# First trip of the expert-weight splitting loop written out ahead of the runtime loop on the sync, scalar and vector engines

A Trainium2 kernel in raw Bass, reviewed for correctness before it was run.

## The reference

~~~python
import numpy as np
import jax
import jax.numpy as jnp
def _softmax(x, axis=-1):
    return jax.nn.softmax(x, axis=axis)
def _gelu(x):
    return jax.nn.gelu(x, approximate=True)
def _silu(x):
    return jax.nn.silu(x)
def _sigmoid(x):
    return jax.nn.sigmoid(x)
def _layernorm(x, axis=-1, eps=1e-05):
    m = jnp.mean(x, axis=axis, keepdims=True)
    v = jnp.var(x, axis=axis, keepdims=True)
    return (x - m) / jnp.sqrt(v + eps)
def _scatter_add(tgt, idx, src, axis=0):
    return tgt.at[idx].add(src)
def _segment_sum(src, seg, n):
    return jax.ops.segment_sum(src, seg, n)
kernel_name = 'mk_decoder_postln_d1_seqx_r4_5d1401'
def setup_inputs(seed: int=0):
    np.random.seed(seed)
    _w = jnp.asarray
    def _rec_inputs():
        import jax
        import jax.numpy as jnp
        _rk = jax.random.key(seed)
        x = -0.0002928 + 1 * jax.random.normal(jax.random.fold_in(_rk, 1), (32, 112, 256), jnp.float32)
        _lenS = 112 - jax.random.randint(jax.random.fold_in(_rk, 7), (32,), 0, max(1, 112 // 4) + 1, jnp.int32)
        _lenS2 = 375 - jax.random.randint(jax.random.fold_in(_rk, 8), (32,), 0, max(1, 375 // 4) + 1, jnp.int32)
        _ctx_1024P = jax.random.normal(jax.random.fold_in(_rk, 11), (32, 16, 256), jnp.float32)
        _ctx_1024c = jax.random.dirichlet(jax.random.fold_in(_rk, 511), 0.3 * jnp.ones((16,), jnp.float32), (32, 375))
        _ctx_1024t = jnp.einsum('bsk,bkd->bsd', _ctx_1024c, _ctx_1024P)
        _ctx_1024t = _ctx_1024t * jax.lax.rsqrt(jnp.mean(jnp.square(_ctx_1024t)) + 1e-12) * 0.953939
        ctx_1024 = -1.39393e-06 + 0.999914 * (_ctx_1024t + 0.3 * jax.random.normal(jax.random.fold_in(_rk, 611), (32, 375, 256), jnp.float32))
        return (x, ctx_1024)
    x, ctx_1024 = _rec_inputs()
    def _L0_attn_setup():
        import jax, jax.numpy as jnp
        import numpy as np
        DIM = 256
        HEADS = 16
        HEAD_DIM = DIM // HEADS
        B, N = (2, 512)
        SCALE = 1.0 / np.float32(np.sqrt(DIM))
        def _split_heads(t):
            b, n, _ = t.shape
            return jnp.moveaxis(t.reshape(b, n, HEADS, HEAD_DIM), 2, 0)
        key = jax.random.key(seed)
        ks = jax.random.split(key, 9)
        s = 0.02
        return {'x': jax.random.normal(ks[0], (B, N, DIM), dtype=jnp.float32), 'Wq': jax.random.normal(ks[1], (DIM, DIM), dtype=jnp.float32) * s, 'bq': jax.random.normal(ks[2], (DIM,), dtype=jnp.float32) * s, 'Wk': jax.random.normal(ks[3], (DIM, DIM), dtype=jnp.float32) * s, 'bk': jax.random.normal(ks[4], (DIM,), dtype=jnp.float32) * s, 'Wv': jax.random.normal(ks[5], (DIM, DIM), dtype=jnp.float32) * s, 'bv': jax.random.normal(ks[6], (DIM,), dtype=jnp.float32) * s, 'Wo': jax.random.normal(ks[7], (DIM, DIM), dtype=jnp.float32) * s, 'bo': jax.random.normal(ks[8], (DIM,), dtype=jnp.float32) * s}
    _L0_attn_all = _L0_attn_setup()
    _L0_attn_in = {k: v for k, v in _L0_attn_all.items() if k in ('Wq', 'bq', 'Wk', 'bk', 'Wv', 'bv', 'Wo', 'bo')}
    del _L0_attn_all
    def _L0_xattn_setup():
        import jax, jax.numpy as jnp
        import numpy as np
        import math
        EMBED_DIM = 256
        NUM_HEADS = 16
        HEAD_DIM = EMBED_DIM // NUM_HEADS
        SUB_HEAD_DIM = HEAD_DIM // 2
        SCALING = 1.0 / math.sqrt(SUB_HEAD_DIM)
        LAMBDA_INIT = 0.8 - 0.6 * math.exp(-0.3 * 0)
        key = jax.random.key(seed)
        ks = jax.random.split(key, 10)
        B, T, D = (2, 512, EMBED_DIM)
        xav = math.sqrt(6.0 / (D + D))
        return {'query': jax.random.normal(ks[0], (B, T, D), jnp.float32), 'key': jax.random.normal(ks[1], (B, T, D), jnp.float32), 'value': jax.random.normal(ks[2], (B, T, D), jnp.float32), 'in_proj_weight': jax.random.uniform(ks[3], (3 * D, D), jnp.float32, -xav, xav), 'in_proj_bias': jnp.zeros((3 * D,), jnp.float32), 'out_proj_weight': jax.random.uniform(ks[4], (D, D), jnp.float32, -xav, xav), 'out_proj_bias': jnp.zeros((D,), jnp.float32), 'lambda_q1': 0.1 * jax.random.normal(ks[5], (SUB_HEAD_DIM,), jnp.float32), 'lambda_k1': 0.1 * jax.random.normal(ks[6], (SUB_HEAD_DIM,), jnp.float32), 'lambda_q2': 0.1 * jax.random.normal(ks[7], (SUB_HEAD_DIM,), jnp.float32), 'lambda_k2': 0.1 * jax.random.normal(ks[8], (SUB_HEAD_DIM,), jnp.float32)}
    _L0_xattn_all = _L0_xattn_setup()
    _L0_xattn_in = {k: v for k, v in _L0_xattn_all.items() if k in ('in_proj_weight', 'in_proj_bias', 'out_proj_weight', 'out_proj_bias', 'lambda_q1', 'lambda_k1', 'lambda_q2', 'lambda_k2')}
    del _L0_xattn_all
    def _L0_ffn_setup():
        import jax, jax.numpy as jnp
        import numpy as np
        B, S, H = (4, 512, 256)
        F = 1024
        E = 8
        JITTER_EPS = 0.01
        def _sparse_mixer_top2(scores, jitter_eps):
            vals, idx = jax.lax.top_k(scores, 2)
            neg_inf = -jnp.inf
            m1 = vals[:, :1]
            factor1 = jnp.maximum(jnp.abs(scores), m1)
            mask1 = (m1 - scores) / factor1 > 2 * jitter_eps
            p1 = jax.nn.softmax(jnp.where(mask1, neg_inf, scores), axis=-1)
            mult1 = jnp.take_along_axis(p1, idx[:, :1], axis=-1)[:, 0]
            m2 = vals[:, 1:2]
            factor2 = jnp.maximum(jnp.abs(scores), m2)
            mask2 = (m2 - scores) / factor2 > 2 * jitter_eps
            top1_onehot = jnp.arange(scores.shape[-1])[None, :] == idx[:, :1]
            s2 = jnp.where(top1_onehot, neg_inf, scores)
            p2 = jax.nn.softmax(jnp.where(mask2, neg_inf, s2), axis=-1)
            mult2 = jnp.take_along_axis(p2, idx[:, 1:2], axis=-1)[:, 0]
            return (mult1, mult2, idx)
        key = jax.random.key(seed)
        k0, k1, k2, k3, k4 = jax.random.split(key, 5)
        hidden_states = jax.random.normal(k0, (B, S, H), dtype=jnp.float32)
        gate_w = jax.random.normal(k1, (E, H), dtype=jnp.float32) * 0.02
        w1 = jax.random.normal(k2, (E, F, H), dtype=jnp.float32) * 0.02
        w2 = jax.random.normal(k3, (E, H, F), dtype=jnp.float32) * 0.02
        w3 = jax.random.normal(k4, (E, F, H), dtype=jnp.float32) * 0.02
        return {'hidden_states': hidden_states, 'gate_w': gate_w, 'w1': w1, 'w2': w2, 'w3': w3}
    _L0_ffn_all = _L0_ffn_setup()
    _L0_ffn_in = {k: v for k, v in _L0_ffn_all.items() if k in ('gate_w', 'w1', 'w2', 'w3')}
    del _L0_ffn_all
    return {'x': x, 'ctx_1024': ctx_1024, 'L0_attn_Wq': _L0_attn_in['Wq'], 'L0_attn_bq': _L0_attn_in['bq'], 'L0_attn_Wk': _L0_attn_in['Wk'], 'L0_attn_bk': _L0_attn_in['bk'], 'L0_attn_Wv': _L0_attn_in['Wv'], 'L0_attn_bv': _L0_attn_in['bv'], 'L0_attn_Wo': _L0_attn_in['Wo'], 'L0_attn_bo': _L0_attn_in['bo'], 'L0_xattn_in_proj_weight': _L0_xattn_in['in_proj_weight'], 'L0_xattn_in_proj_bias': _L0_xattn_in['in_proj_bias'], 'L0_xattn_out_proj_weight': _L0_xattn_in['out_proj_weight'], 'L0_xattn_out_proj_bias': _L0_xattn_in['out_proj_bias'], 'L0_xattn_lambda_q1': _L0_xattn_in['lambda_q1'], 'L0_xattn_lambda_k1': _L0_xattn_in['lambda_k1'], 'L0_xattn_lambda_q2': _L0_xattn_in['lambda_q2'], 'L0_xattn_lambda_k2': _L0_xattn_in['lambda_k2'], 'L0_ffn_gate_w': _L0_ffn_in['gate_w'], 'L0_ffn_w1': _L0_ffn_in['w1'], 'L0_ffn_w2': _L0_ffn_in['w2'], 'L0_ffn_w3': _L0_ffn_in['w3']}
def reference(x, ctx_1024, L0_attn_Wq, L0_attn_bq, L0_attn_Wk, L0_attn_bk, L0_attn_Wv, L0_attn_bv, L0_attn_Wo, L0_attn_bo, L0_xattn_in_proj_weight, L0_xattn_in_proj_bias, L0_xattn_out_proj_weight, L0_xattn_out_proj_bias, L0_xattn_lambda_q1, L0_xattn_lambda_k1, L0_xattn_lambda_q2, L0_xattn_lambda_k2, L0_ffn_gate_w, L0_ffn_w1, L0_ffn_w2, L0_ffn_w3):
    import jax
    import jax.numpy as jnp
    def _L0_attn_ref(x, Wq, bq, Wk, bk, Wv, bv, Wo, bo):
        import jax, jax.numpy as jnp
        import numpy as np
        DIM = 256
        HEADS = 16
        HEAD_DIM = DIM // HEADS
        B, N = (2, 512)
        SCALE = 1.0 / np.float32(np.sqrt(DIM))
        def _split_heads(t):
            b, n, _ = t.shape
            return jnp.moveaxis(t.reshape(b, n, HEADS, HEAD_DIM), 2, 0)
        q = _split_heads(x @ Wq.T + bq)
        k = _split_heads(x @ Wk.T + bk)
        v = _split_heads(x @ Wv.T + bv)
        scores = jnp.einsum('hbnd,hbmd->hbnm', k, q) * SCALE
        attn = jax.nn.softmax(scores, axis=-1)
        out = jnp.einsum('hbnm,hbmd->hbnd', attn, v)
        out = jnp.moveaxis(out, 0, 2).reshape(x.shape[0], x.shape[1], DIM)
        return out @ Wo.T + bo
    def _L0_xattn_ref(query, key, value, in_proj_weight, in_proj_bias, out_proj_weight, out_proj_bias, lambda_q1, lambda_k1, lambda_q2, lambda_k2):
        import jax, jax.numpy as jnp
        import numpy as np
        import math
        EMBED_DIM = 256
        NUM_HEADS = 16
        HEAD_DIM = EMBED_DIM // NUM_HEADS
        SUB_HEAD_DIM = HEAD_DIM // 2
        SCALING = 1.0 / math.sqrt(SUB_HEAD_DIM)
        LAMBDA_INIT = 0.8 - 0.6 * math.exp(-0.3 * 0)
        B, T, D = query.shape
        S = key.shape[1]
        H, hd, sd = (NUM_HEADS, HEAD_DIM, SUB_HEAD_DIM)
        qw, kw, vw = jnp.split(in_proj_weight, 3, axis=0)
        qb, kb, vb = jnp.split(in_proj_bias, 3, axis=0)
        q = query @ qw.T + qb
        k = key @ kw.T + kb
        v = value @ vw.T + vb
        q = q.reshape(B, T, H, hd).transpose(0, 2, 1, 3)
        k = k.reshape(B, S, H, hd).transpose(0, 2, 1, 3)
        v = v.reshape(B, S, H, hd).transpose(0, 2, 1, 3)
        q1, q2 = (q[..., :sd], q[..., sd:])
        k1, k2 = (k[..., :sd], k[..., sd:])
        logits_1 = jnp.einsum('bhtd,bhsd->bhts', q1, k1) * SCALING
        logits_2 = jnp.einsum('bhtd,bhsd->bhts', q2, k2) * SCALING
        a1 = jax.nn.softmax(logits_1, axis=-1)
        a2 = jax.nn.softmax(logits_2, axis=-1)
        lam = jnp.exp(jnp.dot(lambda_q1, lambda_k1)) - jnp.exp(jnp.dot(lambda_q2, lambda_k2)) + LAMBDA_INIT
        diff_weights = a1 - lam * a2
        attn_output = jnp.einsum('bhts,bhsd->bhtd', diff_weights, v)
        attn_output = attn_output * (1.0 - LAMBDA_INIT)
        attn_output = attn_output.transpose(0, 2, 1, 3).reshape(B, T, D)
        output = attn_output @ out_proj_weight.T + out_proj_bias
        return output
    def _L0_ffn_ref(hidden_states, gate_w, w1, w2, w3):
        import jax, jax.numpy as jnp
        import numpy as np
        B, S, H = (4, 512, 256)
        F = 1024
        E = 8
        JITTER_EPS = 0.01
        def _sparse_mixer_top2(scores, jitter_eps):
            vals, idx = jax.lax.top_k(scores, 2)
            neg_inf = -jnp.inf
            m1 = vals[:, :1]
            factor1 = jnp.maximum(jnp.abs(scores), m1)
            mask1 = (m1 - scores) / factor1 > 2 * jitter_eps
            p1 = jax.nn.softmax(jnp.where(mask1, neg_inf, scores), axis=-1)
            mult1 = jnp.take_along_axis(p1, idx[:, :1], axis=-1)[:, 0]
            m2 = vals[:, 1:2]
            factor2 = jnp.maximum(jnp.abs(scores), m2)
            mask2 = (m2 - scores) / factor2 > 2 * jitter_eps
            top1_onehot = jnp.arange(scores.shape[-1])[None, :] == idx[:, :1]
            s2 = jnp.where(top1_onehot, neg_inf, scores)
            p2 = jax.nn.softmax(jnp.where(mask2, neg_inf, s2), axis=-1)
            mult2 = jnp.take_along_axis(p2, idx[:, 1:2], axis=-1)[:, 0]
            return (mult1, mult2, idx)
        Bv, Sv, Hv = hidden_states.shape
        x = hidden_states.reshape(-1, Hv)
        scores = x @ gate_w.T
        mult1, mult2, idx = _sparse_mixer_top2(scores, JITTER_EPS)
        out = jnp.zeros_like(x)
        for e in range(E):
            w_tok = mult1 * (idx[:, 0] == e) + mult2 * (idx[:, 1] == e)
            h = jax.nn.silu(x @ w1[e].T) * (x @ w3[e].T)
            out = out + w_tok[:, None] * (h @ w2[e].T)
        return out.reshape(Bv, Sv, Hv)
    x = _layernorm(x + _L0_attn_ref(x, L0_attn_Wq, L0_attn_bq, L0_attn_Wk, L0_attn_bk, L0_attn_Wv, L0_attn_bv, L0_attn_Wo, L0_attn_bo), axis=-1)
    x = _layernorm(x + _L0_xattn_ref(x, ctx_1024, ctx_1024, L0_xattn_in_proj_weight, L0_xattn_in_proj_bias, L0_xattn_out_proj_weight, L0_xattn_out_proj_bias, L0_xattn_lambda_q1, L0_xattn_lambda_k1, L0_xattn_lambda_q2, L0_xattn_lambda_k2), axis=-1)
    x = _layernorm(x + _L0_ffn_ref(x, L0_ffn_gate_w, L0_ffn_w1, L0_ffn_w2, L0_ffn_w3), axis=-1)
    return x
_drawn_inputs = setup_inputs
def setup_inputs(seed=0):
    import zlib
    import numpy as np
    out = dict(_drawn_inputs(seed))
    spreads = {'L0_xattn_in_proj_bias': (0.0, 0.1), 'L0_xattn_out_proj_bias': (0.0, 0.1)}
    factors = {'L0_attn_Wq': 8.0,
     'L0_attn_bq': 8.0,
     'L0_attn_Wk': 8.0,
     'L0_attn_bk': 8.0,
     'L0_attn_Wv': 5.615,
     'L0_attn_bv': 7.97,
     'L0_attn_Wo': 4.728,
     'L0_attn_bo': 2.932,
     'L0_xattn_lambda_q1': 7.988,
     'L0_xattn_lambda_k1': 4.888,
     'L0_xattn_lambda_q2': 2.943,
     'L0_xattn_lambda_k2': 2.68}
    for name, (base, spread) in spreads.items():
        noise = np.random.default_rng([zlib.crc32(name.encode()), seed]).standard_normal(out[name].shape)
        drawn = base * np.exp(spread * noise) if base else spread * noise
        out[name] = jnp.asarray(drawn.astype(out[name].dtype))
    for name, factor in factors.items():
        out[name] = (out[name] * factor).astype(out[name].dtype)
    return out
~~~

## The kernel before

This version passed the check below.

Parts that the change does not touch are left out, as marked.

~~~python
from contextlib import ExitStack
import concourse.bass as bass
from concourse import mybir
F32 = mybir.dt.float32
F16 = mybir.dt.float16
I32 = mybir.dt.int32
ACT = mybir.ActivationFunctionType
ALU = mybir.AluOpType
AX = mybir.AxisListType
B, T, D = 32, 112, 256
S, SC = 375, 125
H, DH = 16, 16
KD = D // 128
NT = B * T
EXP, FF = 8, 1024
LAMBDA_INIT = 0.2
EPS = 1e-5
VW = DH + 1
VROW = H * VW
TERMS = 3
STACK = TERMS * 32
PAIRS = H // 2
class Phase:
# ... lines 24 to 29 left out
    def sb(self, name, shape, dt):
        return self.ctx.enter_context(self.nc.sbuf_tensor(f"{self.name}_{name}", shape, dt))
    def ps(self, name, shape, dt=F32):
        return self.ctx.enter_context(self.nc.psum_tensor(f"{self.name}_{name}", shape, dt))
    def sem(self, name):
        self.semaphores.append(self.nc.alloc_semaphore(f"{self.name}_{name}"))
# ... lines 36 to 38 left out
class Step:
# ... lines 40 to 50 left out
    def count(self, per, lag=0, off=None):
# ... lines 52 to 55 left out
        return self.m * (self.unroll * per) + (per * (self.c + lag) + off)
def wait_alone(eng, sem, value, holds):
    eng.wait_ge(*holds)
    wait(eng, sem, value)
def wait(eng, sem, value):
    if not isinstance(value, int) or value > 0:
        eng.wait_ge(sem, value)
def pipeline(eng, body, count, unroll, first, lead, lag):
    loops = (count - lead - first) // unroll
    for c in range(-lead, first):
        body(Step(None, c, unroll, count))
    with eng.Fori(0, loops) as m:
        for c in range(first, first + unroll):
            body(Step(m, c, unroll, count))
    for c in range(first + loops * unroll, count + lag):
        body(Step(None, c, unroll, count))
def project(nc, name, src, chunks, width, transposed, values, rows):
# ... lines 73 to 75 left out
    banks = tb + tiles
    with ExitStack() as ctx:
        ph = Phase(nc, ctx, name)
        w = ph.sb("w", [128, nw, KD, D], F32)
# ... lines 80 to 92 left out
        x_loaded = ph.sems("x_loaded", 2)
        stored = ph.sems("stored", 2)
        x_hi_ready, x_ready, bank_full, t_hi_ready, bank_empty = (
            ph.sem(s) for s in ("x_hi_ready", "x_ready", "bank_full", "t_hi_ready", "bank_empty"))
# ... lines 97 to 99 left out
        out_v = values[2].rearrange("(c j p) n -> p c j n", c=chunks, p=rows)
        with nc.Block() as block:
            @block.sync
            def _(sp):
# ... lines 104 to 113 left out
                def body(s):
# ... lines 115 to 119 left out
                    for i, t in enumerate(transposed):
                        for half, out in t[2]:
                            sp.dma_start(out.rearrange("m p n -> p m n")[:, :, bass.ts(s.item(), width)],
                                         (t_hi, t_lo)[half][:, p, KD * i:KD * i + KD]).then_inc(stored[p], 16)
                    sp.dma_start(out_v[:, s.item()], v[0:rows, p]).then_inc(stored[p], 16)
                pipeline(sp, body, chunks, 2, 2, 2, 0)
                for p in range(2):
                    sp.wait_ge(stored[p], 16 * stores * (chunks // 2))
            @block.gpsimd
            def _(pool):
# ... lines 130 to 132 left out
            def _(act):
                act.wait_ge(w_loaded, 16 * w_dmas)
                nc.scalar.activation(w_hi[:], w[:], ACT.Copy).then_inc(w_hi_ready, 1)
                def body(s):
# ... lines 137 to 143 left out
                    p = s.slot()
                    wait(act, stored[p], (s.uses() - 1) * (16 * stores))
                    for j in range(tb):
                        i, m = divmod(j, KD)
# ... lines 148 to 152 left out
            def _(dve):
# ... lines 154 to 156 left out
                def body(s):
# ... lines 158 to 164 left out
                    p = s.slot()
                    wait(dve, stored[p], (s.uses() - 1) * (16 * stores))
                    for j in range(tb):
                        i, m = divmod(j, KD)
# ... lines 169 to 214 left out
SELF = Shape("self", H, 1, T, 2, 1.0 / D ** 0.5)
CROSS = Shape("cross", 2 * H, S // SC, SC, 1, 1.0 / (DH // 2) ** 0.5)
PROBS = 4
SELF_STEPS = {"turn": (1, -4), "row0": (1, 1), "heads": (2, -2), "query": (2, -4), "out0": (3, -1), "proj": (3, -2)}
SELF_READS = {"turn": (1, -4), "row0": (1, 1), "heads": (2, -2), "query": (2, -4), "out0": (0, -2), "proj": (0, -3)}
CROSS_STEPS = {"row1": (0, 0), "out1": (4, -1), "heads": (7, -1), "proj": (9, -1),
               "row0": (13, 1), "out0": (16, 0), "turn": (18, -1), "score": (20, -1)}
CROSS_READS = {"row1": (0, 0), "out1": (5, -1), "heads": (8, -1), "proj": (10, -1),
               "row0": (14, 1), "out0": (17, 0), "turn": (19, -1), "score": (21, -1)}
def attention(nc, sh, key, query, value, resid, wo, bo, x_out, wq=None, bq=None, q_out=None,
# ... lines 225 to 236 left out
    names = list(steps)
    with ExitStack() as ctx:
        ph = Phase(nc, ctx, sh.name)
        ident = ph.sb("ident", [128, 128], F32)
# ... lines 241 to 285 left out
        lam_ready = ph.sem("lam_ready")
        loaded = ph.sems("loaded", nb)
        x_loaded = ph.sems("x_loaded", nb)
        row_loaded = [ph.sems(f"row_loaded{h}_", nb) for h in range(sh.halves)]
# ... lines 290 to 303 left out
        def bank_of(name):
            return bank_step[names.index(name) % 2]
        def run(eng, body):
            pipeline(eng, body, B, nb, nb + max_lag, lead + 1, max_lag)
        def loaded_value(s, lag):
            return s.uses(lag) * (16 * loads)
        with nc.Block() as block:
            @block.sync
            def _(sp):
# ... lines 313 to 323 left out
                def load(s):
# ... lines 325 to 331 left out
                    if is_self:
                        sp.dma_start(kst[0:STACK, p], key.rearrange("(q g) n -> q g n", g=PAIRS)[:, :, keys]).then_inc(loaded[p], 16)
                        unit = STACK // sh.per_pair
                        for i in range(sh.per_pair):
                            sp.dma_start(qst[unit * i:unit * (i + 1), p, :, i * T:(i + 1) * T],
                                         query.rearrange("(q g) n -> q g n", g=PAIRS)[unit * i:unit * (i + 1), :, keys]
                                         ).then_inc(loaded[p], 16)
                    for term, half in () if is_self else enumerate((0, 1, 0)):
                        sp.dma_start(kst[32 * term:32 * term + 32, p],
                                     key[half].rearrange("(g r) n -> r g n", r=32)[:, :, keys]).then_inc(loaded[p], 16)
                    for term, half in () if is_self else enumerate((0, 0, 1)):
                        src = query[half].rearrange("(g i r) n -> i r g n", i=sh.per_pair, r=sh.unit_rows)
                        for i in range(sh.per_pair):
                            row = 32 * term + sh.unit_rows * i
                            sp.dma_start(qst[row:row + sh.unit_rows, p, :, i * T:(i + 1) * T],
                                         src[i, :, :, bass.ts(b, T)]).then_inc(loaded[p], 16)
                    sp.dma_start(val[:, p, 0:chunks * VROW].rearrange("p (c n) -> p c n", c=chunks),
                                 value.rearrange("(b c p) n -> p b c n", c=chunks, p=rows)[:, b]).then_inc(loaded[p], 16)
                    wait(sp, x_bias_ready, s.count(1, lag - nb))
                    sp.dma_start(x_in[:, p], resid[bass.ts(b, T), :]).then_inc(x_loaded[p], 16)
# ... lines 352 to 407 left out
            def _(act):
# ... lines 409 to 414 left out
                def body(s):
                    for e in range(parts):
# ... lines 417 to 437 left out
                        for name, (at, lag) in reads.items():
# ... lines 439 to 441 left out
                            if name in ("row0", "row1"):
# ... lines 443 to 447 left out
                                wait(act, scores_full, s.count(parts, lag - nb))
                                wait(act, loaded[p], loaded_value(s, lag))
                                n = 16 // sh.per_pair
                                act.dma_start(qst[STACK:STACK + 1, p, h * n:h * n + n, :].rearrange(
# ... lines 452 to 558 left out
                                wait(dve, y_ready, s.count(1, lag - nb))
                                nc.vector.tensor_tensor(r[:, p], bank[0:T, 0:D], x_bias[:, p], ALU.add).then_inc(read[name], 1)
                                wait(dve, read[name], s.count(1, lag))
                                nc.vector.bn_stats(stats[:, p], r[:, p]).then_inc(stats_ready, 1)
                            elif name == "turn" and is_self:
                                wait(dve, y_hi_ready, s.count(1, lag))
                                wait(dve, full["query"], s.count(1, lag - nb))
                                nc.vector.tensor_tensor(y_lo[:, p], bank[:, 0:KD * T].rearrange("p (k t) -> p k t", k=KD),
                                                        y_hi[:, p], ALU.subtract).then_inc(read[name], 1)
                            elif name == "query":
                                wait(dve, q_hi_ready, s.count(KD, lag))
                                wait(dve, side_stored[p], (s.uses(lag) - 1) * (16 * side_stores))
                                for m in range(KD):
                                    ins = nc.vector.scalar_tensor_tensor(
                                        out=q_lo[:, p, m], in0=bank[:, m * T:(m + 1) * T], scalar=bq_t[:, m:m + 1],
                                        in1=q_hi[:, p, m], op0=ALU.add, op1=ALU.subtract)
                                ins.then_inc(read[name], 1)
                run(dve, body)
            @block.tensor
            def _(pe):
                pe.wait_ge(ident_ready, 7)
                pe.wait_ge(consts_ready, 1)
                pe.wait_ge(stacks_ready, 1)
                def scores(s, e):
                    g, c = divmod(e, chunks)
                    p = s.slot()
                    if e == 0:
                        wait(pe, loaded[p], loaded_value(s, 0))
                    if g % (groups // sh.halves) == 0 and c == 0:
                        wait(pe, row_loaded[g * sh.halves // groups][p], s.uses() * 16)
                    wait(pe, probs_ready, s.count(parts, 0, e - 1))
                    for n, pair in enumerate(pairs_of(g)):
                        last = nc.tensor.matmul(bank_score[e % 2][0:rows, n * pair_w:(n + 1) * pair_w],
                                                kst[:, p, pair, c * rows:(c + 1) * rows], qst[:, p, pair, :],
                                                start=True, stop=True)
                    last.then_inc(scores_full, 1)
                def maxima(s, e):
                    g, c = divmod(e, chunks)
                    p = s.slot(lead)
                    if e == 0:
                        wait(pe, loaded[p], loaded_value(s, lead))
                    if is_self:
                        wait(pe, max_read, s.count(groups, lead, g - 1))
                        for i in range(4):
                            pair, u = 2 * g + i // 2, i % 2
                            last = nc.tensor.matmul(bank_max[g % 2][0:T, i * T:(i + 1) * T],
                                                    qst[0:STACK, p, pair, u * T:(u + 1) * T], kst[0:STACK, p, pair, :],
                                                    start=True, stop=True)
                        last.then_inc(max_full, 1)
                    else:
                        for i in ((0, 1), (2,), (3,))[c]:
                            wait(pe, max_read, s.count(4 * groups, lead, 4 * g + i - 1))
                            nc.tensor.matmul(bank_max[i % 2][0:T, 0:S], qst[0:STACK, p, g, i * T:(i + 1) * T],
                                             kst[0:STACK, p, g, :], start=True, stop=True).then_inc(max_full, 1)
                def weigh(s, lag, e):
                    g, c = divmod(e, chunks)
                    p = s.slot(lag)
                    per = groups // sh.halves
                    h = g // per
                    bank = bank_out[p % 2 if is_self else h]
                    if g % per == 0 and c == 0:
                        wait(pe, out_read[h], s.count(1, lag - (2 if is_self else 1)))
                    wait(pe, probs_ready, s.count(parts, lag, e + 1))
                    for i in range(4):
                        col = c * VROW + head_of(g, i) * VW
                        last = nc.tensor.matmul(bank[32 * i:32 * i + 32, (g % per) * T:(g % per + 1) * T],
                                                val[:, p, col:col + 32], probs[:, e % PROBS, i * T:(i + 1) * T],
                                                start=c == 0, stop=c == chunks - 1)
                    last.then_inc(probs_used, 1)
                def step(s, name):
                    lag = steps[name][1]
                    p, bank = s.slot(lag), bank_of(name)
                    n = names.index(name)
                    before = names[n - 2]
                    wait(pe, read[before], s.count(1, steps[before][1] - (1 if n < 2 else 0)))
                    if name in ("row0", "row1"):
                        h = int(name[-1])
                        per = groups // sh.halves if is_self else 4 * groups // sh.halves
                        wait(pe, max_read, s.count(per * sh.halves, lag, per * (h + 1)))
                        last = nc.tensor.transpose(bank[0:16, 0:T], mx[:, p, 16 * h:16 * h + 16], ident[0:T, 0:T])
                    elif name in ("out0", "out1"):
                        h = int(name[-1])
                        wait(pe, out_read[h], s.count(1, lag))
                        o = p % 2 if is_self else h
                        for g in range(4):
                            last = nc.tensor.transpose(bank[0:T, 128 * g:128 * g + 128], outs[:, o, g * T:(g + 1) * T], ident[:])
                    elif name == "heads":
                        if is_self:
                            wait(pe, read["out0"], s.count(1, lag))
                        else:
                            wait(pe, heads_ready, s.count(2, lag))
                        for k in range(KD):
                            last = nc.tensor.transpose(bank[:, k * T:(k + 1) * T], heads[:, p, 128 * k:128 * k + 128], ident[0:T, 0:T])
                    elif name == "proj":
                        wait(pe, read["heads"], s.count(1, lag))
                        for k in range(KD):
                            last = nc.tensor.matmul(bank[0:T, 0:D], heads_t[:, p, k], w_out[:, k, :], start=k == 0, stop=k == KD - 1)
                    elif name == "turn":
                        wait(pe, y_ready, s.count(1, lag))
                        for k in range(KD):
                            last = nc.tensor.transpose(bank[:, k * T:(k + 1) * T], y[:, p, 128 * k:128 * k + 128], ident[0:T, 0:T])
                    elif name == "query":
                        wait(pe, read["turn"], s.count(1, lag))
                        terms = [(k, wt, yt) for k in range(KD) for wt, yt in ((wq_hi, y_hi), (wq_lo, y_hi), (wq_hi, y_lo))]
                        for m in range(KD):
                            for n, (k, wt, yt) in enumerate(terms):
                                last = nc.tensor.matmul(bank[:, m * T:(m + 1) * T], wt[:, k, 128 * m:128 * m + 128],
                                                        yt[:, p, k], start=n == 0, stop=n == len(terms) - 1)
                    elif name == "score":
                        wait(pe, read["turn"], s.count(1, lag))
                        for k in range(KD):
                            last = nc.tensor.matmul(bank[0:T, 0:EXP], y_t[:, p, k], gate_w[:, k, :], start=k == 0, stop=k == KD - 1)
                    last.then_inc(full[name], 1)
                def body(s):
                    for e in range(parts):
                        if s.live():
                            scores(s, e)
                        if s.live(lead):
                            maxima(s, e)
                        lag, part = (0, e - sh.lag) if e >= sh.lag else (-1, parts + e - sh.lag)
                        if s.live(lag):
                            weigh(s, lag, part)
                        for name, (at, lag) in steps.items():
                            if at == e and s.live(lag):
                                step(s, name)
                run(pe, body)
WSCALE = 64.0
WCOLS = 2 * KD * FF + FF // 128 * D
ROW = D + 4
CAP = NT + 256
BLOCK = 256
BT = BLOCK // 128
BLOCKS = (2 * NT + EXP * (BLOCK - 1)) // BLOCK
FC = FF // 128
DUMMY = EXP * CAP
def split_weights(nc, weights, out):
    half = WCOLS // 2
    with ExitStack() as ctx:
        ph = Phase(nc, ctx, "weights")
        w = ph.sb("w", [128, 2, half], F32)
        hi = ph.sb("hi", [128, 2, half], F16)
        lo = ph.sb("lo", [128, 2, half], F16)
        loaded, stored = ph.sems("loaded", 2), ph.sems("stored", 2)
        hi_ready, lo_ready = ph.sem("hi_ready"), ph.sem("lo_ready")
        with nc.Block() as block:
            @block.sync
            def _(sp):
                with sp.Fori(0, EXP) as e:
                    for p in range(2):
                        sp.wait_ge(lo_ready, e * 2)
                        sp.dma_start(w[:, p], weights[e, :, p * half:(p + 1) * half]).then_inc(loaded[p], 16)
                    for p in range(2):
                        sp.wait_ge(lo_ready, e * 2 + (p + 1))
                        for h, tile in enumerate((hi, lo)):
                            sp.dma_start(out[e, :, h, p * half:(p + 1) * half], tile[:, p]).then_inc(stored[p], 16)
                for p in range(2):
                    sp.wait_ge(stored[p], 32 * EXP)
            @block.scalar
            def _(act):
                with act.Fori(0, EXP) as e:
                    for p in range(2):
                        act.wait_ge(loaded[p], e * 16 + 16)
                        act.wait_ge(stored[p], e * 32)
                        nc.scalar.activation(hi[:, p], w[:, p], ACT.Copy, scale=WSCALE).then_inc(hi_ready, 1)
            @block.vector
            def _(dve):
                with dve.Fori(0, EXP) as e:
                    for p in range(2):
                        dve.wait_ge(stored[p], e * 32)
                        dve.wait_ge(hi_ready, e * 2 + (p + 1))
                        nc.vector.scalar_tensor_tensor(out=lo[:, p], in0=w[:, p], scalar=WSCALE, in1=hi[:, p],
                                                       op0=ALU.mult, op1=ALU.subtract).then_inc(lo_ready, 1)
def route(nc, scores_in, x2, routed, table_i, table_f):
    BIG = 3.0e38
    JITTER = 0.02
    with ExitStack() as ctx:
        ph = Phase(nc, ctx, "route")
        shape = [T, B, EXP]
        rows = ph.sb("rows", [T, B, ROW], F32)
        names = ("s", "neg", "absv", "d1", "eq1", "pick1", "oh1", "f1", "keep1", "ex1", "s2", "d2", "eq2", "pick2",
                 "oh2", "f2", "keep2", "ex2", "place", "tmp1", "tmp2", "tmp3")
        t = {n: ph.sb(n, shape, F32) for n in names}
        col = {n: ph.sb(n, [T, B], F32) for n in ("m1", "top1", "m2", "top2", "den1", "den2", "slot1", "slot2")}
        both = ph.sb("both", shape, F16)
        slot_i = ph.sb("slot_i", [T, 2, B], I32)
        prio = ph.sb("prio", [T, EXP], F32)
        expert = ph.sb("expert", [T, EXP], F32)
        region = ph.sb("region", [T, EXP], F32)
        token = ph.sb("token", [T, B], F32)
        before = ph.sb("before", [T, T], F16)
        ones = ph.sb("ones", [T, 128], F16)
        onesf = ph.sb("onesf", [128, B], F32)
        total = ph.sb("total", [128, B, EXP], F32)
        running = ph.sb("running", [128, B, EXP], F32)
        steps_i = ph.sb("steps_i", [128, NT // BLOCK], F32)
        block_no = ph.sb("block_no", [128, BLOCKS], F32)
        over = ph.sb("over", [128, EXP, NT // BLOCK], F32)
        nblk = ph.sb("nblk", [128, EXP], F32)
        cum = ph.sb("cum", [128, EXP], F32)
        done = ph.sb("done", [128, BLOCKS, EXP], F32)
        done_n = ph.sb("done_n", [128, BLOCKS, EXP], F32)
        tb = {n: ph.sb(n, [128, BLOCKS], F32) for n in ("first", "used", "off", "off2", "row", "wexp")}
        pad = ph.sb("pad", [128, BT, ROW], F32)
        pad_i = ph.sb("pad_i", [128, EXP], F32)
        pad_row = ph.sb("pad_row", [128, EXP], I32)
        regions = ph.sb("regions", [128, EXP], F32)
        bank_rank, bank_total = ph.ps("bank_rank", [128, 512]), ph.ps("bank_total", [128, 512])
        loaded, rows_loaded, consts_ready, ops, exp_ready, both_ready, counted, placed, scattered, pad_ready, padded = (
            ph.sem(n) for n in ("loaded", "rows_loaded", "consts_ready", "ops", "exp_ready", "both_ready", "counted",
                                "placed", "scattered", "pad_ready", "padded"))
        padding_ready = ph.sem("padding_ready")
        with nc.Block() as block:
            @block.sync
            def _(sp):
                sp.dma_start(t["s"][:], scores_in.rearrange("(b t) e -> t b e", t=T)).then_inc(loaded, 16)
                sp.dma_start(rows[:, :, 0:D], x2.rearrange("(b t) n -> t b n", t=T)[:, :, 0:D]).then_inc(rows_loaded, 16)
                sp.wait_ge(pad_ready, 1)
                sp.wait_ge(padding_ready, 4)
                for e in range(EXP):
                    at = sp.value_load(pad_row[0:1, e:e + 1], min_val=0, max_val=DUMMY - BLOCK)
                    sp.dma_start(routed[bass.ds(at, BLOCK), :].rearrange("(p j) n -> p j n", j=BT), pad[:]).then_inc(padded, 16)
                sp.dma_start(routed[DUMMY:DUMMY + BLOCK, :].rearrange("(p j) n -> p j n", j=BT), pad[:]).then_inc(padded, 16)
                sp.wait_ge(padded, 16 * (EXP + 1))
            @block.gpsimd
            def _(pool):
                small = dict(allow_small_or_imprecise_dtypes=True)
                pool.iota(prio[:], pattern=[[-1, EXP]], base=EXP, channel_multiplier=0, **small).then_inc(consts_ready, 1)
                pool.iota(expert[:], pattern=[[1, EXP]], base=0, channel_multiplier=0, **small).then_inc(consts_ready, 1)
                pool.iota(region[:], pattern=[[CAP, EXP]], base=0, channel_multiplier=0, **small).then_inc(consts_ready, 1)
                pool.iota(regions[:], pattern=[[CAP, EXP]], base=0, channel_multiplier=0, **small).then_inc(consts_ready, 1)
                pool.iota(token[:], pattern=[[T, B]], base=0, channel_multiplier=1, **small).then_inc(consts_ready, 1)
                pool.iota(steps_i[:], pattern=[[BLOCK, NT // BLOCK]], base=0, channel_multiplier=0, **small).then_inc(consts_ready, 1)
                pool.iota(block_no[:], pattern=[[1, BLOCKS]], base=0, channel_multiplier=0, **small).then_inc(consts_ready, 1)
                pool.memset(ones[:], 1.0).then_inc(consts_ready, 1)
                pool.memset(onesf[:], 1.0).then_inc(consts_ready, 1)
                pool.wait_ge(consts_ready, 9)
                pool.affine_select(out=before[:], in_=ones[:, 0:T], compare_op=ALU.is_gt, fill=0.0, base=0,
                                   pattern=[[1, T]], channel_multiplier=-1).then_inc(consts_ready, 1)
                pool.memset(pad[:], 0.0).then_inc(padding_ready, 1)
                pool.wait_ge(padding_ready, 1)
                pool.iota(pad[:, :, D:D + 1], pattern=[[1, BT], [0, 1]], base=2 * NT, channel_multiplier=BT, **small).then_inc(padding_ready, 1)
                pool.wait_ge(padding_ready, 2)
                pool.memset(pad[:, :, D + 1:D + 2], -1.0).then_inc(padding_ready, 1)
                pool.wait_ge(padding_ready, 3)
                pool.memset(pad[:, :, D + 2:ROW], 0.0).then_inc(padding_ready, 1)
                pool.wait_ge(placed, 6)
                for b in range(B):
                    for c in range(2):
                        pool.indirect_dma_start(routed[:, :], bass.IndirectOffsetOnAxis(ap=slot_i[:, c, b:b + 1], axis=0),
                                                rows[:, b, :], None).then_inc(scattered, 16)
                pool.wait_ge(scattered, 32 * B)
            @block.scalar
            def _(act):
                for n, (d, ex) in enumerate((("d1", "ex1"), ("d2", "ex2"))):
                    act.wait_ge(exp_ready, 2 * n + 1)
                    nc.scalar.activation(t[ex][:], t[d][:], ACT.Exp, scale=-1.0).then_inc(exp_ready, 1)
            @block.tensor
            def _(pe):
                pe.wait_ge(both_ready, 1)
                pe.wait_ge(consts_ready, 10)
                flat = both[:].rearrange("p b e -> p (b e)")
                nc.tensor.matmul(bank_rank[0:T, 0:B * EXP], before[:], flat, start=True, stop=True)
                nc.tensor.matmul(bank_total[:, 0:B * EXP], ones[:], flat, start=True, stop=True).then_inc(counted, 1)
            @block.vector
            def _(dve):
                n_ops = [0]
                def then(ins):
                    n_ops[0] += 1
                    ins.then_inc(ops, 1)
                    dve.wait_ge(ops, n_ops[0])
                def over_e(x):
                    return x[:, :, None].to_broadcast(shape)
                def over_b(x):
                    return x[:, None, :].to_broadcast(shape)
                tt, v = nc.vector.tensor_tensor, nc.vector
                dve.wait_ge(loaded, 16)
                dve.wait_ge(consts_ready, 10)
                s = t["s"][:]
                then(v.tensor_reduce(col["m1"][:], s, AX.X, ALU.max))
                then(tt(t["d1"][:], over_e(col["m1"][:]), s, ALU.subtract))
                tt(t["eq1"][:], over_e(col["m1"][:]), s, ALU.is_equal).then_inc(exp_ready, 1)
                then(v.scalar_tensor_tensor(out=t["absv"][:], in0=s, scalar=-1.0, in1=s, op0=ALU.mult, op1=ALU.max))
                then(tt(t["pick1"][:], t["eq1"][:], over_b(prio[:]), ALU.mult))
                then(v.tensor_reduce(col["top1"][:], t["pick1"][:], AX.X, ALU.max))
                then(tt(t["oh1"][:], t["pick1"][:], over_e(col["top1"][:]), ALU.is_equal))
                then(tt(t["f1"][:], t["absv"][:], over_e(col["m1"][:]), ALU.max))
                then(v.scalar_tensor_tensor(out=t["keep1"][:], in0=t["f1"][:], scalar=JITTER, in1=t["d1"][:],
                                            op0=ALU.mult, op1=ALU.is_ge))
                then(v.scalar_tensor_tensor(out=t["s2"][:], in0=t["oh1"][:], scalar=-BIG, in1=s, op0=ALU.mult, op1=ALU.add))
                then(v.tensor_reduce(col["m2"][:], t["s2"][:], AX.X, ALU.max))
                then(tt(t["d2"][:], over_e(col["m2"][:]), t["s2"][:], ALU.subtract))
                dve.wait_ge(exp_ready, 2)
                tt(t["eq2"][:], over_e(col["m2"][:]), t["s2"][:], ALU.is_equal).then_inc(exp_ready, 1)
                then(tt(t["f2"][:], t["absv"][:], over_e(col["m2"][:]), ALU.max))
                then(tt(t["pick2"][:], t["eq2"][:], over_b(prio[:]), ALU.mult))
                then(v.tensor_reduce(col["top2"][:], t["pick2"][:], AX.X, ALU.max))
                then(tt(t["oh2"][:], t["pick2"][:], over_e(col["top2"][:]), ALU.is_equal))
                tt(both[:], t["oh1"][:], t["oh2"][:], ALU.add).then_inc(both_ready, 1)
                then(v.scalar_tensor_tensor(out=t["keep2"][:], in0=t["f2"][:], scalar=JITTER, in1=t["d2"][:],
                                            op0=ALU.mult, op1=ALU.is_ge))
                dve.wait_ge(exp_ready, 4)
                then(tt(t["tmp1"][:], t["ex1"][:], t["keep1"][:], ALU.mult))
                then(tt(t["tmp2"][:], t["ex2"][:], t["keep2"][:], ALU.mult))
                then(v.tensor_reduce(col["den1"][:], t["tmp1"][:], AX.X, ALU.add))
                then(v.tensor_reduce(col["den2"][:], t["tmp2"][:], AX.X, ALU.add))
                dve.wait_ge(rows_loaded, 16)
                v.reciprocal(rows[:, :, D + 2], col["den1"][:]).then_inc(placed, 1)
                v.reciprocal(rows[:, :, D + 3], col["den2"][:]).then_inc(placed, 1)
                v.tensor_copy(rows[:, :, D], token[:]).then_inc(placed, 1)
                then(tt(t["tmp3"][:], t["oh1"][:], over_b(expert[:]), ALU.mult))
                v.tensor_reduce(rows[:, :, D + 1], t["tmp3"][:], AX.X, ALU.add).then_inc(placed, 1)
                dve.wait_ge(counted, 1)
                then(v.tensor_copy(total[:].rearrange("p b e -> p (b e)"), bank_total[:, 0:B * EXP]))
                for e in range(EXP):
                    last = v.tensor_tensor_scan(running[:, :, e], onesf[:], total[:, :, e], 0.0, ALU.mult, ALU.add)
                then(last)
                then(tt(t["place"][:].rearrange("p b e -> p (b e)"), bank_rank[0:T, 0:B * EXP],
                        running[0:T].rearrange("p b e -> p (b e)"), ALU.add))
# ... lines 877 to 906 left out
def experts(nc, routed, weights, table_i, table_f, y_out):
    with ExitStack() as ctx:
        ph = Phase(nc, ctx, "experts")
        w = ph.sb("w", [128, 2, 2, WCOLS], F16)
# ... lines 911 to 937 left out
        w2 = lambda p, half, f: w[:, p, half, 2 * KD * FF + f * D:2 * KD * FF + (f + 1) * D]
        with nc.Block() as block:
            @block.sync
            def _(sp):
# ... lines 942 to 1100 left out
def finish(nc, x2, y_in, out):
    per = NT // 128
    chunks = 4
    n = per // chunks
    with ExitStack() as ctx:
        ph = Phase(nc, ctx, "finish")
        x = ph.sb("x", [128, chunks, n, D], F32)
# ... lines 1108 to 1115 left out
        consts = ph.sb("consts", [128, 3, n], F32)
        loaded = ph.sems("loaded", chunks)
        stored, consts_ready, half_sum, sum_ready, stats_ready, mv_ready, small, out_ready = (
            ph.sem(s) for s in ("stored", "consts_ready", "half_sum", "sum_ready", "stats_ready", "mv_ready",
                                "small", "out_ready"))
        rows = lambda a: a.rearrange("(p c i) n -> c p i n", c=chunks, i=n)
        with nc.Block() as block:
            @block.sync
            def _(sp):
                for c in range(chunks):
                    sp.dma_start(y1[:, c], rows(y_in[0:NT, :])[c]).then_inc(loaded[c], 16)
                    sp.dma_start(y2[:, c], rows(y_in[NT:2 * NT, :])[c]).then_inc(loaded[c], 16)
                    sp.dma_start(x[:, c], rows(x2)[c, :, :, 0:D]).then_inc(loaded[c], 16)
                for c in range(chunks):
                    sp.wait_ge(out_ready, n * (c + 1))
                    sp.dma_start(rows(out)[c], x[:, c]).then_inc(stored, 16)
                sp.wait_ge(stored, 16 * chunks)
            @block.gpsimd
            def _(pool):
# ... lines 1135 to 1146 left out
                for c in range(chunks):
                    pool.wait_ge(loaded[c], 48)
                    pool.tensor_tensor(y1[:, c], y1[:, c], y2[:, c], ALU.add).then_inc(half_sum, 1)
                    if c:
# ... lines 1151 to 1171 left out
def decoder(nc, a):
    dram = lambda name, shape, dt: nc.dram_tensor(name, shape, dt)
    with ExitStack() as ctx:
# ... lines 1175 to 1186 left out
        table_i = ctx.enter_context(nc.sbuf_tensor("table_i", [128, 2, BLOCKS], I32))
        table_f = ctx.enter_context(nc.sbuf_tensor("table_f", [128, 2, BLOCKS], F32))
# ... lines 1189 to 1206 left out
def kernel(x, ctx_1024, L0_attn_Wq, L0_attn_bq, L0_attn_Wk, L0_attn_bk, L0_attn_Wv, L0_attn_bv, L0_attn_Wo, L0_attn_bo,
           L0_xattn_in_proj_weight, L0_xattn_in_proj_bias, L0_xattn_out_proj_weight, L0_xattn_out_proj_bias,
           L0_xattn_lambda_q1, L0_xattn_lambda_k1, L0_xattn_lambda_q2, L0_xattn_lambda_k2,
           L0_ffn_gate_w, L0_ffn_w1, L0_ffn_w2, L0_ffn_w3):
    import numpy as np
    import concourse.bacc as bacc
    from concourse.bass_utils import run_bass_kernel_spmd
    def cols(b):
# ... lines 1215 to 1242 left out
    a = {n[3:]: nc.dram_tensor(n, v.shape, mybir.dt.from_np(v.dtype), kind="ExternalInput").ap() for n, v in arrays.items()}
    a["out"] = nc.dram_tensor("out_0", (NT, D), F32, kind="ExternalOutput").ap()
# ... lines 1245 to 1248 left out
~~~

## The change

The phase splits each expert's scaled fp32 weights into an fp16 high part and an fp16 remainder, two half-tiles per expert. The change emits expert 0 as straight code with constant addresses and constant semaphore targets, then runs experts 1 to 7 in the runtime loop. The shared helper `each` does this for all three engines, and `wait` drops the first-trip waits whose target is zero.

~~~diff
--- before.py
+++ after.py
@@ -700,35 +700,42 @@
         lo = ph.sb("lo", [128, 2, half], F16)
         loaded, stored = ph.sems("loaded", 2), ph.sems("stored", 2)
         hi_ready, lo_ready = ph.sem("hi_ready"), ph.sem("lo_ready")
         with nc.Block() as block:
+            def each(eng, body):
+                body(0)
+                with eng.Fori(1, EXP) as e:
+                    body(e)
             @block.sync
             def _(sp):
-                with sp.Fori(0, EXP) as e:
+                def body(e):
                     for p in range(2):
-                        sp.wait_ge(lo_ready, e * 2)
+                        wait(sp, lo_ready, e * 2)
                         sp.dma_start(w[:, p], weights[e, :, p * half:(p + 1) * half]).then_inc(loaded[p], 16)
                     for p in range(2):
-                        sp.wait_ge(lo_ready, e * 2 + (p + 1))
+                        wait(sp, lo_ready, e * 2 + (p + 1))
                         for h, tile in enumerate((hi, lo)):
                             sp.dma_start(out[e, :, h, p * half:(p + 1) * half], tile[:, p]).then_inc(stored[p], 16)
+                each(sp, body)
                 for p in range(2):
                     sp.wait_ge(stored[p], 32 * EXP)
             @block.scalar
             def _(act):
-                with act.Fori(0, EXP) as e:
+                def body(e):
                     for p in range(2):
-                        act.wait_ge(loaded[p], e * 16 + 16)
-                        act.wait_ge(stored[p], e * 32)
+                        wait(act, loaded[p], e * 16 + 16)
+                        wait(act, stored[p], e * 32)
                         nc.scalar.activation(hi[:, p], w[:, p], ACT.Copy, scale=WSCALE).then_inc(hi_ready, 1)
+                each(act, body)
             @block.vector
             def _(dve):
-                with dve.Fori(0, EXP) as e:
+                def body(e):
                     for p in range(2):
-                        dve.wait_ge(stored[p], e * 32)
-                        dve.wait_ge(hi_ready, e * 2 + (p + 1))
+                        wait(dve, stored[p], e * 32)
+                        wait(dve, hi_ready, e * 2 + (p + 1))
                         nc.vector.scalar_tensor_tensor(out=lo[:, p], in0=w[:, p], scalar=WSCALE, in1=hi[:, p],
                                                        op0=ALU.mult, op1=ALU.subtract).then_inc(lo_ready, 1)
+                each(dve, body)
 def route(nc, scores_in, x2, routed, table_i, table_f):
     BIG = 3.0e38
     JITTER = 0.02
     with ExitStack() as ctx:
~~~

## The check

The check is the build for the chip, then a run in the instruction-level simulator with its race detector on. The run must end, and the outputs must be finite and agree with the reference within bounds. The ways it can end:

A. it passes
B. a data race: two accesses to the same memory (SBUF, PSUM or DRAM) that nothing orders, a PSUM bank conflict among them
C. a semaphore race: a wait that different increments can meet, or an increment or clear that is not ordered with a wait and can change what the wait sees
D. deadlock or hang: instructions wait on each other for ever, whether the build finds the cycle, the simulator stops, or the run times out
E. NaN or inf turns up in an output or on the way
F. wrong values: finite, but they differ from the reference by more than the check allows
G. a read of memory that was never written or still holds another tile's data, or an access out of bounds
H. the build refuses the kernel: no space, an operand or instruction that the hardware rules do not allow, or a check of the builder such as low-precision accumulation
I. the chip stops the program with an error

## The review, before the run

Only `split_weights` changes. The questions are whether the peeled trip plus seven loop trips makes the same sequence as eight loop trips, and whether any dropped wait ordered something.

**Trip count.** `each` emits `body(0)` and then `eng.Fori(1, EXP)` with EXP = 8, so e runs 0, then 1 to 7. All three engines use the same helper, so they agree. The last DRAM index is 7, inside both `weights` and `out`.

**Dropped waits.** `wait` skips only a Python int that is not positive. At e = 0 that drops `lo_ready >= 0` on sync and `stored[p] >= 0` on scalar and vector. These were met at once in the old version and ordered nothing. Kept at e = 0 are `loaded[p] >= 16`, `hi_ready >= p+1` and `lo_ready >= p+1`. In the loop `e * 2` is a register expression rather than an int, so every wait is emitted.

**`w`.** Written by the sync loads, read by scalar and vector. The load of trip e waits for `lo_ready >= 2e`. For e = 1 that is 2, so both vector instructions of trip 0 are done. Each followed its own `hi_ready`, so the scalar reads are done too. The vector read follows the load through `loaded` and then `hi_ready`. Safe.

**`hi`.** Scalar writes it after `stored[p] >= 32e`, and two 16-count stores per half per trip make 32. At e = 1 the wait needs 32, so both stores of trip 0 have landed. The next stores on that semaphore wait for a later `lo_ready`, which cannot come before this scalar write. No early increment can fill the count. Safe.

**`lo`.** Vector has the same `stored[p] >= 32e` wait. The stores follow `lo_ready >= 2e + p + 1`, which also covers `hi` through `hi_ready`. Safe.

**Totals.** `loaded[p]` ends at 128, with a last wait of 7*16+16 = 128. `stored[p]` ends at 256, and the wait after `each(sp, body)` asks for 32*8 = 256. `hi_ready` and `lo_ready` end at 16, with last waits of 14+2 = 16. Each in-flight load has its own semaphore per half, and trip e+1's load cannot start before trip e's load has been consumed.

**Deadlock.** On trip 0 sync issues both loads unconditionally, scalar needs only `loaded`, vector needs only `hi_ready`, and sync then stores. Nothing waits on a later step. On trip 1 scalar needs trip 0's stores, which sync has already issued.

**Shapes and builder.** `weights[0, :, ...]` and `out[0, :, h, ...]` give [128, 3072], as the register index does, matching `w[:, p]` and `tile[:, p]`. `pipeline` already mixes constant-index and register-index DMAs on one semaphore. It also places a runtime loop after straight code inside a helper, so both forms build. `each` and each local `body` are defined before use, and no name shadows `wait` or `EXP`. The one form not seen elsewhere in the visible code is a loop starting at 1. The two-argument calls read as start and end.

**Phase boundary.** The first sync instruction is now an unguarded DMA into `w`. The old wait for zero gave no protection against an earlier phase either, so any needed ordering must come from the block or `Phase` boundary, which is unchanged.

**Numerics and SBUF.** Same operations, dtypes, scale and tiles: 24 KiB plus 12 plus 12 per partition. No PSUM is used.

The place deserving least trust is `eng.Fori(1, EXP)`. If the second argument were a trip count rather than an end, the loop would run to e = 8, out of bounds. The old `Fori(0, EXP)` cannot tell the two readings apart. The usual start/end reading makes this unlikely.

A 95%, B 1%, C 1%, D 0.5%, E 0.25%, F 0.5%, G 0.5%, H 1%, I 0.25%.

Forecast: A.

## The result

The version passed the check.

## Which parts matter

Each of these was run through the same check:

- the change without its part at lines 718 to 731 (from `with act.Fori(0, EXP) as e:`) of the kernel before: passed the check

## Why

The change replaces eight loop trips with one written-out trip and seven loop trips. It holds because each engine still passes through e = 0 to 7 in order, and because every semaphore target is an absolute function of e.

**Trip count.** `body(0)` is followed by `with eng.Fori(1, EXP) as e:`, with EXP = 8. The final wait `sp.wait_ge(stored[p], 32 * EXP)` asks for 256, and each trip adds 32, so eight sync trips are needed to reach it. Fewer would hang there; one more would index past expert 7.

The run without the part at lines 718 to 731 tests this separately. There the scalar and vector engines keep their old eight-trip loops while sync uses the peeled form. With fewer than eight sync trips, scalar's last wait, `loaded[p]` at 128, would never be met. A ninth would wait for `lo_ready` at 17 or more, and vector only reaches 16. That run passed, so sync's form makes exactly eight trips. It also shows that the peeled and plain forms can face each other.

**Dropped waits.** `wait` leaves out only a Python int that is not positive. At e = 0 these are `lo_ready` at 0 and `stored[p]` at 0, which hold at once. The first loop trip has e = 1, where the targets are 2 and 32. In the loop `e * 2` and `e * 32` are not Python ints, so the waits are emitted.

**`w`.** The load of trip e follows `wait(sp, lo_ready, e * 2)`, which means both vector instructions of the trip before have completed. Each of those waited for its `hi_ready`, so the scalar reads are over too. In the other direction, scalar waits for `loaded[p]` at 16e + 16, and vector inherits that order through `hi_ready`.

**`hi` and `lo`.** Both writers wait for `stored[p]` at 32e. That is the full count of all earlier stores on that half, two stores of 16 per trip. The stores of trip e wait for `lo_ready` at 2e + p + 1, so they cannot add to `stored[p]` before the writers of trip e have passed their wait. Two DMAs share the semaphore, but only their full sum is ever trusted.

**Slips that would have broken it (not run).** With `Fori(0, EXP)` left inside `each`, expert 0 would be done twice. On the second pass at e = 0 scalar would find `loaded[p] >= 16` and `stored[p] >= 0` already met, so it could overwrite `hi` while vector or the first stores still read it, and read `w` while sync's second load writes it. Counting the loop's targets from zero, as e - 1, would likewise let the loop's waits pass one trip too early.

**Not settled.** No run isolates the removal of the zero waits from the peeling, and no run peels only the scalar and vector engines. Nothing shown gives the time gained or lost.

## On a chip

No hardware run is shown. The reuse of `hi` and `lo` and the reads of `w` rest on full DMA counts (`stored[p]` at 32e, `loaded[p]` at 16e + 16); the Trainium skill's "DMA: Bandwidth & Descriptors" page says that nothing short of a DMA's full count means its data has landed. The reuse of `w` rests on `lo_ready`. By the code the order should therefore not depend on DMA timing, while the cost of the loop and the exact fp16 split on the chip are left open.

## The review in hindsight

The forecast was right. The deciding step was counting the peeled trip plus seven loop trips against the last waits: 128 for `loaded[p]`, 256 for `stored[p]` and 16 for the two ready semaphores. It went together with the check that only targets of zero are dropped at e = 0 and that e = 1 asks for 2 and 32.

The review named `eng.Fori(1, EXP)` as the least trusted place and said that the old `Fori(0, EXP)` "cannot tell the two readings apart". That is correct: the start/end reading was an assumption until the check ran. For the other reading it named only the out-of-bounds index at e = 8. In the full version the three engines would overrun together, so that is the fault to expect there. No step of the review is contradicted by the runs.

## What to carry to other kernels

When the first trip of a loop is written out, check that the loop starts at the next index and that the semaphore targets still count from the very first trip. Then compare the total increments with the last wait on each engine. On the peeled trip a wait whose target is zero orders nothing; dropping any other wait needs its own argument. Where several DMAs share a semaphore, trust only the full sum, and check that no later DMA can add to it before the counted ones have landed.
